# A change to a kernel

A Trainium2 kernel in raw Bass. Each change is traced through the code before it is run; then its result is given, and at the end why.

## The inputs

The reference program's inputs, by name, type and shape:

~~~text
x: float32 [64, 128, 128]
cond_1024: float32 [64, 128]
ctx_1024: float32 [64, 77, 128]
L0_xcond_w_ada: float32 [128, 1152]
L0_xcond_b_ada: float32 [1152]
L0_xcond_w_qkv: float32 [128, 384]
L0_xcond_b_qkv: float32 [384]
L0_xcond_w_so: float32 [128, 128]
L0_xcond_b_so: float32 [128]
L0_xcond_w_q: float32 [128, 128]
L0_xcond_b_q: float32 [128]
L0_xcond_w_kv: float32 [128, 256]
L0_xcond_b_kv: float32 [256]
L0_xcond_w_co: float32 [128, 128]
L0_xcond_b_co: float32 [128]
L0_xcond_w_m1: float32 [128, 1024]
L0_xcond_b_m1: float32 [1024]
L0_xcond_w_m2: float32 [512, 128]
L0_xcond_b_m2: float32 [128]
L1_xcond_W_mod: float32 [128, 768]
L1_xcond_b_mod: float32 [768]
L1_xcond_W_qkv: float32 [128, 384]
L1_xcond_b_qkv: float32 [384]
L1_xcond_W_proj: float32 [128, 128]
L1_xcond_b_proj: float32 [128]
L1_xcond_W_qc: float32 [128, 128]
L1_xcond_b_qc: float32 [128]
L1_xcond_W_kvc: float32 [128, 256]
L1_xcond_b_kvc: float32 [256]
L1_xcond_W_cproj: float32 [128, 128]
L1_xcond_b_cproj: float32 [128]
L1_xcond_W_mlp1: float32 [128, 512]
L1_xcond_b_mlp1: float32 [512]
L1_xcond_W_mlp2: float32 [512, 128]
L1_xcond_b_mlp2: float32 [128]
L2_xcond_adaln_w: float32 [128, 768]
L2_xcond_adaln_b: float32 [768]
L2_xcond_qkv_w: float32 [128, 384]
L2_xcond_qkv_b: float32 [384]
L2_xcond_sa_proj_w: float32 [128, 128]
L2_xcond_sa_proj_b: float32 [128]
L2_xcond_q_w: float32 [128, 128]
L2_xcond_q_b: float32 [128]
L2_xcond_kv_w: float32 [128, 256]
L2_xcond_kv_b: float32 [256]
L2_xcond_ca_proj_w: float32 [128, 128]
L2_xcond_ca_proj_b: float32 [128]
L2_xcond_fc1_w: float32 [128, 512]
L2_xcond_fc1_b: float32 [512]
L2_xcond_fc2_w: float32 [512, 128]
L2_xcond_fc2_b: float32 [128]
L3_xcond_ln_gamma: float32 [128]
L3_xcond_ln_beta: float32 [128]
L3_xcond_Wq: float32 [128, 128]
L3_xcond_Wk: float32 [128, 128]
L3_xcond_Wv: float32 [128, 128]
L3_xcond_router_W: float32 [384, 3]
L3_xcond_router_b: float32 [3]
L3_xcond_e_w1: float32 [3, 384, 256]
L3_xcond_e_b1: float32 [3, 256]
L3_xcond_e_w2: float32 [3, 256, 128]
L3_xcond_e_b2: float32 [3, 128]
L3_xcond_gate_w1: float32 [384, 128]
L3_xcond_gate_b1: float32 [128]
L3_xcond_gate_w2: float32 [128, 128]
L3_xcond_gate_b2: float32 [128]
L3_xcond_out_w: float32 [128, 128]
L3_xcond_out_b: float32 [128]
~~~

## The kernel

This version passes the check below. Parts that the changes do not touch are left out, as marked.

~~~python
from contextlib import ExitStack
from dataclasses import dataclass
import concourse.bass as bass
from concourse import mybir
F32 = mybir.dt.float32
F32R = mybir.dt.float32r
ALU = mybir.AluOpType
ACT = mybir.ActivationFunctionType
AX = mybir.AxisListType
B, T, C = 64, 128, 128
S = 77
H, D = 16, 8
WIN, SHIFT = 64, 32
HID = 512
G = 4
NG = B // G
GT = G * T
TOPK = 16
E = 3
RH = 2 * C
NEG = -3.0e38
SCALE = float(D) ** -0.5
BANK = 512
# ... lines 24 to 50 left out
def after(engine, sem, value):
    if isinstance(value, int) and value <= 0:
        return
    assert isinstance(value, int) or value.min_val > 0
    engine.wait_ge(sem, value)
# ... lines 56 to 58 left out
        engine.nop(nofuse=True)
class Resident:
    pass
def resident(nc, ctx):
    r = Resident()
    def sb(name, shape):
        return ctx.enter_context(nc.sbuf_tensor(name, shape, F32))
    r.x = sb("x_res", [T, B, C])
    r.ctxT = sb("ctxT", [C, B, S])
# ... lines 68 to 75 left out
    def W(name, c0=0, n=C):
        w = r.w3 if name in W3_WIDTH else r.w
        return w[:, W_AT[name] + c0:W_AT[name] + c0 + n]
    def bcol(name, k=0):
        return r.bias[:, B_AT[name] + k:B_AT[name] + k + 1]
    r.W, r.bcol = W, bcol
    return r
def setup_phase(nc, r, io):
    r.x_in = [nc.alloc_semaphore(f"x_in{k}") for k in range(4)]
    r.w_in = nc.alloc_semaphore("w_in")
    r.x_v, r.ctx_v = io["x"].rearrange("b t c -> t b c"), io["ctx"].rearrange("b s c -> s b c")
    with nc.cleanup_on_exit(), ExitStack() as ctx:
        def sb(name, shape):
            return ctx.enter_context(nc.sbuf_tensor(name, shape, F32))
        def sem(name):
            return nc.alloc_semaphore(name)
# ... lines 92 to 169 left out
            nc.tensor.matmul(modps[0:E, 3, 7 * B:8 * B], r.W("rw", 2 * E, E), r.condT[:, :],
                             start=True, stop=True).then_inc(mod_ps, 1)
# ... lines 172 to 180 left out
def attention_phase(nc, r, layer, kind):
    window, cross, topk = kind == "window", kind in ("cross", "topk"), kind == "topk"
    split = layer > 0
    keys = S if cross else T
    KW = keys + keys % 2 if split else keys
    NU = 2 if window else 4
# ... lines 187 to 189 left out
    rows = T if window else keys
# ... lines 191 to 212 left out
    with nc.cleanup_on_exit(), ExitStack() as ctx:
        tag = f"{kind}{layer}_"
        def sb(name, shape, dtype=F32):
            return ctx.enter_context(nc.sbuf_tensor(tag + name, shape, dtype))
        def ps(name, shape):
            return ctx.enter_context(nc.psum_tensor(tag + name, shape, F32))
        def sem(name):
            return nc.alloc_semaphore(tag + name)
# ... lines 221 to 229 left out
        if split:
            qT, kT = sb("qT", [C, 2, GT], F32R), sb("kT", [C, 2, G * KW], F32R)
        else:
            qT, kT = sb("qT", [C, 2, GT]), sb("kT", [C, 2, G * keys])
# ... lines 234 to 243 left out
        pT = sb("pT", [T, 2, BANK])
# ... lines 245 to 250 left out
        t_ps = ps("t", [T, 2, BANK])
        o_ps = ps("o", [T, 2, BANK])
        l_ps = ps("l", [T, BANK])
        r_ps = ps("r", [T, BANK])
        s_scores, s_max, s_dif, s_exp = sem("scores"), sem("max"), sem("dif"), sem("exp")
# ... lines 256 to 262 left out
        s_xT, s_hT, s_kps, s_kT, s_qps, s_qT = sem("xT"), sem("hT"), sem("kps"), sem("kT"), sem("qps"), sem("qT")
        s_vps, s_v = sem("vps"), sem("v")
# ... lines 265 to 417 left out
        def _(act):
# ... lines 419 to 430 left out
            def normalised_out(g):
                act.wait_ge(s_nrmT, g + 1)
                nc.scalar.copy(r.ctxnT[:, G * g:G * g + G, :],
                               l_ps[:, 0:G * S].rearrange("c (b s) -> c b s", s=S)).then_inc(s_nrm, 1)
            def modulate(g, bs=range(G)):
                if scale_at is None:
# ... lines 437 to 439 left out
                    nc.scalar.copy(hT[:, :], l_ps[:, :]).then_inc(s_hT, 1)
# ... lines 441 to 464 left out
            def keys_out(g, par):
                if split:
                    for q in range(4):
                        after(act, s_quarter[q], QB * g)
                    act.wait_ge(s_kps, g + 1)
                    nc.scalar.activation(kT[:, 0, :], l_ps[:, 0:G * KW], ACT.Identity, bias=bk
                                         ).then_inc(s_kT, 1)
                    return
                after(act, s_half1, HB * (g - 1))
                for q in range(4):
                    after(act, s_quarter[q], QB * (g - 1))
                act.wait_ge(s_kps, g + 1)
                nc.scalar.activation(kT[:, par, :], l_ps[:, 0:G * keys], ACT.Identity, bias=bk
                                     ).then_inc(s_kT, 1)
            def values_out(g, par):
                if topk:
                    act.wait_ge(s_vps, g + 1)
                    nc.scalar.copy(vp[0:keys, par, :, :, 0:D],
                                   l_ps[0:keys, :].rearrange("p (b h d) -> p b h d", b=G, d=D)).then_inc(s_v, 1)
            def queries_out(g, par):
# ... lines 485 to 488 left out
                act.wait_ge(s_qps, g + 1)
                nc.scalar.activation(qT[:, 0 if split else par, :], l_ps[:, :], ACT.Identity, bias=bq
                                     ).then_inc(s_qT, 1)
# ... lines 492 to 502 left out
            def body(i, par, first, units, pre, ln):
                for u in range(NS if units else PGT + 1):
                    c = lagged(u, LT, first, units)
                    if c is not None:
# ... lines 507 to 509 left out
                        nc.scalar.copy(pT[0:rows, c % 2, :], t_ps[0:rows, c % 2, :]).then_inc(s_pT, 1)
                    c = lagged(u, LO, first, units)
                    if c is not None and c % NU == NU - 1:
# ... lines 513 to 516 left out
                        nc.scalar.copy(oT[:, b % 2, :], o_ps[:, b % 2, 0:NU * T]).then_inc(s_oT, 1)
                    if units and topk:
                        n = NS * i + u
                        act.wait_ge(s_top, n + 1)
                        nc.scalar.activation(nmx[:, u % 2, :], top[:, u % 2, :, 0], ACT.Copy, scale=-SCALE
                                             ).then_inc(s_dif, 1)
                        after(act, s_probT, n - 3)
                        act.wait_ge(s_cut, n + 1)
                        act.wait_ge(s_dif, n + 1)
# ... lines 526 to 531 left out
                    if c is not None and not topk:
                        act.wait_ge(s_dif, NS * i + c + 1)
# ... lines 534 to 584 left out
        def _(dve):
# ... lines 586 to 640 left out
            def values_out(g, par, w):
                if topk:
                    return
                dve.wait_ge(s_vps, NV * g + w + 1)
                if window:
                    for a in range(2):
                        p0 = WIN * a
                        last = nc.vector.tensor_copy(
                            vp[p0:p0 + WIN, par, :, w, :, (D + 1) * a:(D + 1) * a + D],
                            l_ps[p0:p0 + WIN, :].rearrange("p (b h d) -> p b h d", b=G, d=2 * D)
                            [:, :, :, D * a:D * a + D])
                    last.then_inc(s_v, 1)
                else:
                    nc.vector.tensor_copy(vp[0:keys, par, :, :, 0:D],
                                          l_ps[0:keys, :].rearrange("p (b h d) -> p b h d", b=G, d=D)
                                          ).then_inc(s_v, 1)
            def max_and_difference(i, u):
# ... lines 658 to 665 left out
                nc.vector.tensor_tensor(prob[:, u % 4, :].rearrange("p (h k) -> p h k", h=HU), sc,
                                        m.broadcast_to([T, HU, cols // HU]), ALU.subtract).then_inc(s_dif, 1)
# ... lines 668 to 774 left out
        def _(pe):
            def transpose_context(g):
# ... lines 777 to 779 left out
                else:
                    pe.wait_ge(s_v, g)
# ... lines 782 to 785 left out
            def transpose_normalised(g):
                if g < 2:
                    pe.wait_ge(s_v, 2)
# ... lines 789 to 795 left out
            def transpose_xn(g):
# ... lines 797 to 805 left out
                last.then_inc(s_xT, 1)
            def project_keys(g):
                if cross:
                    pe.wait_ge(s_raw, g + 1)
                pe.wait_ge(s_hT, g + 1)
                nc.tensor.matmul(l_ps[:, 0:G * KW], wk, source[:, G * g:G * g + G, :] if cross else hT[:, :],
                                 start=True, stop=True).then_inc(s_kps, 1)
            def project_queries(g):
                pe.wait_ge(s_klo if split else s_kT, g + 1)
                nc.tensor.matmul(l_ps[:, :], wq, hT[:, :], start=True, stop=True).then_inc(s_qps, 1)
            def project_values(g, w):
                if w == 0:
                    pe.wait_ge(s_qlo if split else s_qT, g + 1)
                else:
                    pe.wait_ge(s_v, NV * g + w)
                for b in range(G):
                    if window:
                        for a in range(2):
                            last = nc.tensor.matmul(l_ps[WIN * a:WIN * a + WIN, b * C:(b + 1) * C],
                                                    hT[:, b * T + WIN * w:b * T + WIN * w + WIN], wv,
                                                    start=True, stop=True)
                    else:
                        lhs = source[:, G * g + b, :] if cross else hT[:, b * T:(b + 1) * T]
                        last = nc.tensor.matmul(l_ps[0:keys, b * C:(b + 1) * C], lhs, wv,
                                                start=True, stop=True)
                last.then_inc(s_vps, 1)
            def scores(i, u, par):
                n = NS * i + u
                if u == 0 and not split:
                    pe.wait_ge(s_qT, i + 1)
                if split and u == 0:
                    for q in range(4):
                        pe.wait_ge(s_quarter[q], QB * i + QB)
                if not split and u < NU:
                    for q in range(4 // NU * u, 4 // NU * (u + 1)):
                        pe.wait_ge(s_quarter[q], QB * i + QB)
                if u == NS // 2:
                    pe.wait_ge(s_half1, HB * i + HB)
                if topk:
                    after(pe, s_exp, n - 1)
                else:
                    after(pe, s_dif, n - 1)
                b, g = divmod(u, NU)
                if split:
                    last = product3(nc, s_ps[:, u % 2, 0:HU * KW],
                                    [r.qz[:, g, k, b * T:(b + 1) * T] for k in range(2)],
                                    [r.kbd[:, par, :, k, b * KW:(b + 1) * KW] for k in range(2)])
                elif window:
                    for w in range(2):
                        c0 = b * T + WIN * w
                        last = nc.tensor.matmul(s_ps[WIN * w:WIN * w + WIN, u % 2, 0:cols],
                                                qT[:, par, c0:c0 + WIN],
                                                r.kbd[:, HU * g:HU * g + HU, c0:c0 + WIN],
                                                start=True, stop=True)
                else:
                    last = nc.tensor.matmul(s_ps[:, u % 2, 0:cols], qT[:, par, b * T:(b + 1) * T],
                                            r.kbd[:, HU * g:HU * g + HU, b * keys:(b + 1) * keys],
                                            start=True, stop=True)
                last.then_inc(s_scores, 1)
# ... lines 865 to 872 left out
            def values_times_probs(i, c, par):
# ... lines 874 to 877 left out
                if c % NS == 0:
                    pe.wait_ge(s_v, NV * i + NV) if c == 0 else None
# ... lines 880 to 978 left out
def packed_attention_layer(nc, r, layer):
# ... lines 980 to 996 left out
    with nc.cleanup_on_exit(), ExitStack() as ctx:
        tag = f"attn{layer}_"
        def sb(name, shape, dtype=F32):
            return ctx.enter_context(nc.sbuf_tensor(tag + name, shape, dtype))
        def ps(name, shape):
            return ctx.enter_context(nc.psum_tensor(tag + name, shape, F32))
        def sem(name):
            return nc.alloc_semaphore(tag + name)
# ... lines 1005 to 1008 left out
        qT, kT = sb("qT", [C, 2, GT], F32R), sb("kT", [C, 2, GT], F32R)
# ... lines 1010 to 1012 left out
        pT = sb("pT", [T, 2, 2, BANK])
# ... lines 1014 to 1017 left out
        s_ps, t_ps = ps("s", [T, 2, BANK]), ps("t", [T, 2, BANK])
        o_ps, r_ps = ps("o", [T, BANK]), ps("r", [T, BANK])
        l_ps, f_ps = ps("l", [T, BANK]), ps("f", [T, BANK])
        s_init, s_zero = sem("init"), sem("zero")
        s_stats, s_mv, s_var, s_rstd, s_xn = sem("stats"), sem("mv"), sem("var"), sem("rstd"), sem("xn")
        s_xT, s_hT, s_kps, s_kT, s_klo = sem("xT"), sem("hT"), sem("kps"), sem("kT"), sem("klo")
        s_qps, s_qT, s_qlo, s_vps, s_v, s_ctx = sem("qps"), sem("qT"), sem("qlo"), sem("vps"), sem("v"), sem("ctx")
        s_kp, s_qp = [sem("kp0"), sem("kp1")], [sem("qp0"), sem("qp1")]
        s_qf = [sem("qf0"), sem("qf1")]
        s_scores, s_max, s_mhi, s_mlo = sem("scores"), sem("max"), sem("mhi"), sem("mlo")
# ... lines 1028 to 1039 left out
        def there(before, left, d):
            return -before <= d < left
# ... lines 1042 to 1049 left out
        def pack_queries(engine, g, buf):
            s_sent = s_qf if g < 2 else s_qp
            engine.wait_ge(s_qlo, g + 1)
            for gp in range(2):
                for p, part in enumerate((0, 1, 0)):
                    for h in (2 * gp, 2 * gp + 1):
                        engine.dma_start(r.qp[p:C:4, buf, h, :].bitcast(F32),
                                         qT[32 * h:32 * h + 32, part, :].bitcast(F32)).then_inc(s_sent[gp], 16)
                engine.dma_start(r.qp[3:C:4, buf, 2 * gp:2 * gp + 2, :].bitcast(F32),
                                 r.zero[:, :, :].broadcast_to([32, 2, GT])).then_inc(s_sent[gp], 16)
        @block.sync
        def _(sp):
            def pack_keys(g, buf):
# ... lines 1063 to 1065 left out
                for gp in range(2):
                    for p, part in enumerate((0, 0, 1)):
                        for h in (2 * gp, 2 * gp + 1):
                            sp.dma_start(r.kp[p:C:4, buf, h, 0:G * a.KW].bitcast(F32),
                                         kT[32 * h:32 * h + 32, part, 0:G * a.KW].bitcast(F32)).then_inc(s_kp[gp], 16)
# ... lines 1071 to 1079 left out
        def _(pool):
# ... lines 1081 to 1088 left out
            def stage_context(g):
                q = g - NG
                if q > 0:
                    pool.wait_ge(s_vps, g)
# ... lines 1093 to 1117 left out
        def _(act):
            def modulate(g, bs=range(G)):
                a, q = at(g)
                if a.cross:
                    if bs[-1] == G - 1:
                        act.wait_ge(s_xT, g + 1)
                        nc.scalar.copy(hT[:, :], l_ps[:, :]).then_inc(s_hT, 1)
# ... lines 1125 to 1133 left out
            def keys_out(g):
                for gp in range(2):
                    after(act, s_kp[gp], PK * g)
                act.wait_ge(s_kps, g + 1)
                a, _ = at(g)
                nc.scalar.activation(kT[:, 0, 0:G * a.KW], l_ps[:, 0:G * a.KW], ACT.Identity, bias=a.bk).then_inc(s_kT, 1)
            def queries_out(g):
                if g > 0:
                    queries_packed(act, g - 1)
                act.wait_ge(s_qps, g + 1)
                nc.scalar.activation(qT[:, 0, :], l_ps[:, :], ACT.Identity, bias=at(g)[0].bq).then_inc(s_qT, 1)
            def columns_out(g, b, has_max, has_out):
# ... lines 1146 to 1153 left out
                nc.scalar.copy(om[:, b % 2, :], o_ps[:, 0:OW]).then_inc(s_om, 1)
# ... lines 1155 to 1211 left out
        def _(dve):
# ... lines 1213 to 1237 left out
            def low_keys(g):
                a, _ = at(g)
                n = G * a.KW
                dve.wait_ge(s_kT, g + 1)
                nc.vector.scalar_tensor_tensor(kT[:, 1, 0:n], l_ps[:, 0:n], a.bk, kT[:, 0, 0:n].bitcast(F32),
                                               ALU.add, ALU.subtract).then_inc(s_klo, 1)
            def low_queries(g):
                dve.wait_ge(s_qT, g + 1)
                nc.vector.scalar_tensor_tensor(qT[:, 1, :], l_ps[:, :], at(g)[0].bq, qT[:, 0, :].bitcast(F32),
                                               ALU.add, ALU.subtract).then_inc(s_qlo, 1)
            def values_out(g, buf):
                after(dve, s_pv, NS * (g - 2))
                dve.wait_ge(s_vps, g + 1)
                keys = at(g)[0].keys
                vals = l_ps[0:keys, :].rearrange("p (b g c a d) -> p (b g) c a d", b=G, g=4, c=2, d=D)
                to = vp[0:keys, buf, :, :, :, :, :].rearrange("p b g c a d -> p (b g) c a d")
                for a in range(2):
                    last = nc.vector.tensor_copy(to[:, :, :, a, 9 * a:9 * a + D], vals[:, :, :, a, :])
                last.then_inc(s_v, 1)
# ... lines 1257 to 1343 left out
        def _(pe):
            def transpose_xn(g):
# ... lines 1346 to 1349 left out
                last.then_inc(s_xT, 1)
            def project_keys(g):
                a, q = at(g)
                if a.cross:
                    pe.wait_ge(s_ctx, 16 * q + 16)
                pe.wait_ge(s_hT, g + 1)
                nc.tensor.matmul(l_ps[:, 0:G * a.KW], a.wk, ctxs[:, :] if a.cross else hT[:, :],
                                 start=True, stop=True).then_inc(s_kps, 1)
            def project_queries(g):
                pe.wait_ge(s_klo, g + 1)
                nc.tensor.matmul(l_ps[:, :], at(g)[0].wq, hT[:, :], start=True, stop=True).then_inc(s_qps, 1)
            def project_values(g):
                pe.wait_ge(s_qlo, g + 1)
                a, _ = at(g)
                for b in range(G):
                    lhs = ctxs[:, b * a.KW:b * a.KW + S] if a.cross else hT[:, b * T:(b + 1) * T]
                    last = nc.tensor.matmul(l_ps[0:a.keys, b * C:(b + 1) * C], lhs, a.wv, start=True, stop=True)
                last.then_inc(s_vps, 1)
# ... lines 1368 to 1401 left out
            def values_times_probs(g, c, buf):
# ... lines 1403 to 1406 left out
                if c == 0:
                    pe.wait_ge(s_v, g + 1)
# ... lines 1409 to 1424 left out
            def keep_clock(g, buf, count):
                pe.wait_ge(s_v, min(g + 2, NT))
# ... lines 1427 to 1506 left out
def split_weights(nc, copy, engine, parts, w, done, base):
    copy(parts[:, 0, :], w).then_inc(done, 1)
    engine.wait_ge(done, base + 1)
    nc.vector.tensor_tensor(parts[:, 1, :], w, parts[:, 0, :].bitcast(F32), ALU.subtract).then_inc(done, 1)
def mlp_phase(nc, r, layer):
# ... lines 1512 to 1518 left out
    with nc.cleanup_on_exit(), ExitStack() as ctx:
        tag = f"mlp{layer}_"
        def sb(name, shape, dtype=F32):
            return ctx.enter_context(nc.sbuf_tensor(tag + name, shape, dtype))
        def ps(name, shape):
            return ctx.enter_context(nc.psum_tensor(tag + name, shape, F32))
        def sem(name):
            return nc.alloc_semaphore(tag + name)
# ... lines 1527 to 1531 left out
        half = sb("half", [C, 2, GT]) if swiglu else None
# ... lines 1533 to 1536 left out
        l_ps, y_ps, r_ps = ps("l", [C, BANK]), ps("y", [C, 2, BANK]), ps("r", [T, BANK])
        u_ps = ps("u", [C, 4, BANK])
        s_stats, s_mv, s_var, s_rstd, s_xn = sem("stats"), sem("mv"), sem("var"), sem("rstd"), sem("xn")
        s_xT, s_hT, s_hhi, s_hlo, s_pg, s_pgps, s_x = (
            sem(n) for n in ("xT", "hT", "hhi", "hlo", "pg", "pgps", "x"))
        s_w, s_zeroed = sem("w"), sem("zeroed")
        s_up, s_half, s_hid, s_hi, s_lo, s_down = (sem(n) for n in ("up", "half", "hid", "hi", "lo", "down"))
# ... lines 1544 to 1558 left out
        def _(pool):
# ... lines 1560 to 1578 left out
            def body(g, par, late, work, add, nxt, nxt2):
                for c in range(NC if work else 0):
# ... lines 1581 to 1583 left out
                    if swiglu or c < NC - 1:
                        pool.wait_ge(s_hi, n + 1)
                        nc.gpsimd.tensor_tensor(hid2[:, c, 1, :], hid[:, c % NB, :], hid2[:, c, 0, :].bitcast(F32),
                                                ALU.subtract).then_inc(s_lo, 1)
            iterations(pool, body, prologue)
        @block.vector
        def _(dve):
# ... lines 1591 to 1609 left out
            def split_h(g, par):
# ... lines 1611 to 1614 left out
                nc.vector.tensor_tensor(hT2[:, par, 1, :], hT[:, :], hT2[:, par, 0, :].bitcast(F32),
                                        ALU.subtract).then_inc(s_hlo, 1)
# ... lines 1617 to 1626 left out
            def body(g, par, late, work, add, nxt, nxt2):
                for c in range(NC if work or add else 0):
# ... lines 1629 to 1654 left out
                    if c == 3 and not swiglu:
                        dve.wait_ge(s_hi, n + 1)
                        after(dve, s_lo, n)
                        nc.vector.tensor_tensor(hid2[:, c, 1, :], hid[:, c % NB, :], hid2[:, c, 0, :].bitcast(F32),
                                                ALU.subtract).then_inc(s_lo, 1)
            iterations(dve, body, prologue)
        @block.scalar
        def _(act):
# ... lines 1663 to 1682 left out
            def body(g, par, late, work, add, nxt, nxt2):
                for c in range(NC):
# ... lines 1685 to 1690 left out
                    if swiglu and (work if c else late):
                        after(act, s_down, n - 4)
                        act.wait_ge(s_hid, n)
                        nc.scalar.copy(hid2[:, (c - 1) % NC, 0, :], hid[:, (c - 1) % NB, :]).then_inc(s_hi, 1)
# ... lines 1695 to 1705 left out
        def _(pe):
            def transpose_xn(g):
# ... lines 1708 to 1711 left out
                last.then_inc(s_xT, 1)
            def parts(w, c0):
                return [w[:, k, c0:c0 + C] for k in range(2)]
            def up(g, c, par):
# ... lines 1716 to 1721 left out
                if swiglu:
                    product3(nc, u_ps[:, (2 * c) % 4, :], parts(w1, c * C), x)
                    product3(nc, u_ps[:, (2 * c + 1) % 4, :], parts(w1, HID + c * C), x).then_inc(s_up, 1)
                else:
                    product3(nc, u_ps[:, c, :], parts(w1, c * C), x).then_inc(s_up, 1)
# ... lines 1727 to 1752 left out
def refine_phase(nc, r, io, split):
    K4 = G * S
    NK = 1 + 2 * E
    NU = (1 + 2 * E) * 2 * C
    scale = float(C) ** -0.5
    with nc.cleanup_on_exit(), ExitStack() as ctx:
        tag = "refine_"
        def sb(name, shape, dtype=F32):
            return ctx.enter_context(nc.sbuf_tensor(tag + name, shape, dtype))
        def ps(name, shape):
            return ctx.enter_context(nc.psum_tensor(tag + name, shape, F32))
        def sem(name):
            return nc.alloc_semaphore(tag + name)
# ... lines 1766 to 1771 stand in the diff
        ones, diag, arb = sb("ones", [E, T]), sb("diag", [E, B, E]), sb("arb", [T, B, E])
        stats, mv = sb("stats", [T, G, 6]), sb("mv", [T, G, 2])
        vareps, rstd = sb("vareps", [T, G]), sb("rstd", [T, G])
        xn = sb("xn", [T, G, C])
        nx, ev = sb("nx", [C, 2 if split else 3, GT]), sb("ev", [C, 2, GT])
# ... lines 1777 to 1783 stand in the diff
        rl, rmx, rdif, rexp = sb("rl", [T, G, E]), sb("rmx", [T, G]), sb("rdif", [T, G, E]), sb("rexp", [T, G, E])
        rden2, rrd, probs = sb("rden2", [T, G]), sb("rrd", [T, G]), sb("probs", [T, G, E])
        g1 = sb("g1", [C, GT])
        th, routed, y = sb("th", [T, G, C]), sb("routed", [T, 2, G, C]), sb("y", [T, 2, G, C])
        eo, acc = sb("eo", [T, 2, E * C]), sb("acc", [T, 2, 2, C])
        hid = r.w3[:, 0:2 * E * GT].rearrange("c (k t) -> c k t", t=GT)
        assert W_AT["g1"] >= 2 * E * GT or not split
        if not split:
            hid = sb("hid", [C, 2 * E, GT])
        l_ps, s_ps, t_ps, g_ps = ps("l", [C, BANK]), ps("s", [T, BANK]), ps("t", [C, BANK]), ps("g", [T, BANK])
        u_ps, e_ps = ps("u", [C, 2, BANK]), ps("e", [T, 2, BANK])
        s_w3, s_rows, s_const = sem("w3"), sem("rows"), sem("const")
        s_w1hi, s_w1lo = sem("w1hi"), sem("w1lo")
# ... lines 1797 to 1804 stand in the diff
        s_tps, s_pT, s_eps, s_ev = sem("tps"), sem("pT"), sem("eps"), sem("ev")
        s_rps, s_rl, s_rmax, s_rdif, s_rexp, s_rsum, s_rrd, s_probs = (
# ... lines 1807 to 1812 left out
        def there(g):
            return 0 <= g < NG
        def by_batch(ap, n):
# ... lines 1816 to 1831 stand in the diff
            sp.wait_ge(s_w3, 16)
            sp.wait_ge(s_rows, 32)
# ... lines 1834 to 1836 left out
        def _(pool):
# ... lines 1838 to 1840 left out
            def evidence_low(g):
                pool.wait_ge(s_evhi, g + 1)
                nc.gpsimd.tensor_tensor(evs[:, g % 2, 1, :], ev[:, g % 2, :], evs[:, g % 2, 0, :].bitcast(F32),
                                        ALU.subtract).then_inc(s_evlo, 1)
            def normalised_low(g):
                pool.wait_ge(s_nxhi, g + 1)
                nc.gpsimd.tensor_tensor(nxs[:, g % 3, 1, :], nx[:, g % 2, :], nxs[:, g % 3, 0, :].bitcast(F32),
                                        ALU.subtract).then_inc(s_nxlo, 1)
            def prepare():
                nc.gpsimd.memset(ones[:, :], 1.0).then_inc(s_const, 1)
                nc.gpsimd.tensor_copy(b2bc[:, :, :], r.bias[:, B_AT["b2"]:B_AT["b2"] + E]
                                      .rearrange("c (e a) -> c e a", a=1).broadcast_to([C, E, C])).then_inc(s_b2bc, 1)
                pool.wait_ge(s_rows, 32)
# ... lines 1854 to 1864 stand in the diff
                pool.wait_ge(s_d, g + 1)
                nc.gpsimd.tensor_tensor(y[:, p], routed[:, p], r.x[:, G * g:G * g + G, :], ALU.add).then_inc(s_y, 1)
            for i in range(-3, NG + 1):
# ... lines 1868 to 1873 left out
                if split and there(i + 1):
                    evidence_low(i + 1)
                if split and there(i + 2):
# ... lines 1877 to 1880 left out
        def _(dve):
# ... lines 1882 to 1891 left out
            def apply(g):
                after(dve, s_xT, g)
                dve.wait_ge(s_rstd, g + 1)
                for b in range(G):
                    last = nc.vector.tensor_scalar(xn[:, b:b + 1, :], r.x[:, G * g + b:G * g + b + 1, :],
                                                   mv[:, b, 0:1], rstd[:, b:b + 1], ALU.subtract, ALU.mult)
# ... lines 1898 to 1900 left out
                nc.vector.tensor_copy(evs[:, g % 2, 0, :], ev[:, g % 2, :]).then_inc(s_evhi, 1)
            def normalised_high(g):
# ... lines 1903 to 1912 stand in the diff
                dve.wait_ge(s_max, g + 1)
                nc.vector.tensor_tensor(by_batch(dif[:, :], S), by_batch(s_ps[:, 0:K4], S),
                                        spread(mx[:, :], S), ALU.subtract).then_inc(s_dif, 1)
            def softmax(g):
                dve.wait_ge(s_exp, g + 1)
                nc.vector.tensor_reduce(den[:, :], by_batch(prob[:, :], S), AX.X, ALU.add).then_inc(s_den, 1)
# ... lines 1919 to 1922 left out
                nc.vector.tensor_tensor(by_batch(pn[:, :], S), by_batch(prob[:, :], S),
                                        spread(rden[:, :], S), ALU.mult).then_inc(s_pn, 1)
            def router_difference(g):
                dve.wait_ge(s_rps, g + 1)
                if g == 0:
                    dve.wait_ge(s_arb, 1)
# ... lines 1929 to 1943 left out
            def prepare():
                nc.vector.tensor_tensor(
                    diag[:, :, :], r.anchor_rt[:, :].rearrange("e (b a) -> e b a", a=1).broadcast_to([E, B, E]),
                    r.ident[0:E, 0:E].rearrange("e (a k) -> e a k", a=1).broadcast_to([E, B, E]), ALU.mult
                    ).then_inc(s_diag, 1)
            def prepared():
                dve.wait_ge(s_prep, 1)
                for k in range(NK):
                    bias = r.bcol("e1", k) if k < 2 * E else r.bcol("g1")
                    last = nc.vector.tensor_scalar(anchor[:, k, :], e_ps[:, 0, k * B:(k + 1) * B], bias, None, ALU.add)
                last.then_inc(s_anchor, 1)
                dve.wait_ge(s_const, 2)
                nc.vector.scalar_tensor_tensor(
                    b2t[:, :, :], e_ps[:, 1, 0:E * C].rearrange("t (e c) -> t e c", e=E), 0.5,
# ... lines 1958 to 1963 stand in the diff
                    dve.wait_ge(s_rows, 32)
                dve.wait_ge(s_gps, g + 1)
                nc.vector.tensor_tensor(th[:, :, :], g_ps[:, :].rearrange("t (b c) -> t b c", b=G),
# ... lines 1967 to 1993 left out
            for i in range(-3, NG):
# ... lines 1995 to 1998 left out
                if split and there(i + 1):
# ... lines 2000 to 2002 left out
                if there(i + 1):
                    router_difference(i + 1)
# ... lines 2005 to 2011 stand in the diff
                if there(i):
                    gate_bias(i)
# ... lines 2014 to 2025 left out
        def _(act):
            def normalised(g):
                if not split:
                    after(act, s_up, NK * (g - 2))
# ... lines 2030 to 2038 stand in the diff
            def weights_out(g):
                act.wait_ge(s_tps, g + 1)
                nc.scalar.copy(pT[:, :], t_ps[0:S, :]).then_inc(s_pT, 1)
            def evidence_out(g):
                act.wait_ge(s_eps, g + 1)
                nc.scalar.copy(ev[:, g % 2, :], t_ps[:, :]).then_inc(s_ev, 1)
            def exponentials(g):
                after(act, s_pn, g)
                act.wait_ge(s_dif, g + 1)
# ... lines 2048 to 2055 left out
            def hidden(g, k):
# ... lines 2057 to 2059 left out
                out = g1 if k == 0 else hid[:, k - 1]
                for b in range(G):
                    at = G * g + b
                    last = nc.scalar.activation(
                        out[:, b * T:(b + 1) * T], u_ps[:, (NK * g + k) % 2, b * T:(b + 1) * T], ACT.Silu,
                        bias=anchor[:, 2 * E if k == 0 else k - 1, at:at + 1])
# ... lines 2066 to 2082 stand in the diff
                    hidden(i, 0)
                if mid:
                    weights_out(i + 1)
# ... lines 2086 to 2089 left out
                if now:
                    hidden(i, 2)
                if new:
# ... lines 2093 to 2100 stand in the diff
                    queries_out(i + 2)
                if now:
                    hidden(i, 5)
                    hidden(i, 6)
                if new:
# ... lines 2106 to 2110 left out
                if i == -2:
                    prepare()
                    prepared()
# ... lines 2114 to 2169 stand in the diff
                                     r.W("e1", (e * 3 + 2) * RH + c * C), r.condT[:, :], start=True, stop=True)
                nc.tensor.matmul(e_ps[:, 0, 2 * E * B:NK * B], r.W("g1", 2 * C), r.condT[:, :], start=True, stop=True)
                for k in range(2 * E):
                    nc.tensor.matmul(u_ps[:, k // 4, k % 4 * C:(k % 4 + 1) * C], r.W("e2", k * C), r.W("ow"),
                                     start=True, stop=True)
                pe.wait_ge(s_b2bc, 1)
                for e in range(E):
                    nc.tensor.matmul(e_ps[:, 1, e * C:(e + 1) * C], b2bc[:, e, :], r.W("ow"), start=True, stop=True)
                pe.wait_ge(s_const, 1)
                pe.wait_ge(s_diag, 1)
                nc.tensor.matmul(g_ps[:, 0:B * E], ones[:, :], diag[:, :, :], start=True, stop=True
                                 ).then_inc(s_prep, 1)
            def up(g, k):
                n = NK * g + k
                if n == 0:
# ... lines 2185 to 2190 stand in the diff
                    w = ("g1", 0, C) if k == 0 else ("e1", ((k - 1) // 2) * 3 * RH + (k - 1) % 2 * C, RH)
                    nc.tensor.matmul(bank, r.W(w[0], w[1]), nx[:, g % NXB, :], start=True, stop=False)
                    nc.tensor.matmul(bank, r.W(w[0], w[1] + w[2]), ev[:, g % 2, :], start=False, stop=True
# ... lines 2194 to 2197 left out
                a = E * 2 * RH if k == 0 else (k - 1) // 2 * 2 * RH + (k - 1) % 2 * C
                d = C if k == 0 else RH
                product3(nc, bank, [w1s[:, p, a:a + C] for p in range(2)],
# ... lines 2201 to 2205 left out
            def gate(g):
                after(pe, s_rl, min(g + 2, NG))
                pe.wait_ge(s_hid, NK * g + 1)
                for b in range(G):
                    last = nc.tensor.matmul(g_ps[:, b * C:(b + 1) * C], g1[:, b * T:(b + 1) * T], r.W("g2"),
                                            start=True, stop=True)
                last.then_inc(s_gps, 1)
            def down(g, b):
# ... lines 2214 to 2217 left out
                for k in range(2 * E):
                    if b == 0:
                        pe.wait_ge(s_hid, NK * g + 2 + k)
# ... lines 2221 to 2226 stand in the diff
                    up(i, 0)
                if mid:
                    transpose_weights(i + 1)
# ... lines 2230 to 2235 left out
                if new:
                    transpose_xn(i + 2)
                if now:
# ... lines 2239 to 2254 stand in the diff
                    scores(i + 2)
                if i == -2:
                    prepare()
# ... lines 2258 to 2261 left out
def build(nc, io):
    with ExitStack() as ctx:
        r = resident(nc, ctx)
        with ExitStack() as first:
            r.ctxnT = first.enter_context(nc.sbuf_tensor("ctxnT", [C, B, S], F32))
            with (nc.sbuf_tensor("kbd", [C, H, GT], F32) as r.kbd, nc.sbuf_tensor("ctx_rstd", [S, B], F32) as r.ctx_rstd,
# ... lines 2268 to 2280 left out
def packed(inputs):
    import numpy as np
    def a(name):
        return np.asarray(inputs[name])
    def rows(w):
        n = w.shape[0] // C
        return w.reshape(n, C, w.shape[1]).transpose(1, 0, 2).reshape(C, n * w.shape[1])
    def columns(*vectors):
        return np.concatenate([v.reshape(-1, C) for v in vectors]).T
    L0, L1, L2, L3 = "L0_xcond_", "L1_xcond_", "L2_xcond_", "L3_xcond_"
    e_w1, e_w2 = a(L3 + "e_w1"), a(L3 + "e_w2")
    matrices = {
        "qkv0": a(L0 + "w_qkv"), "so0": a(L0 + "w_so"), "q0": a(L0 + "w_q"), "kv0": a(L0 + "w_kv"),
        "co0": a(L0 + "w_co"), "m1_0": a(L0 + "w_m1"), "m2_0": rows(a(L0 + "w_m2")),
        "qkv1": a(L1 + "W_qkv"), "so1": a(L1 + "W_proj"), "q1": a(L1 + "W_qc"), "kv1": a(L1 + "W_kvc"),
# ... lines 2296 to 2302 stand in the diff
    }
    vectors = {
        "mod": columns(a(L0 + "b_ada"), a(L1 + "b_mod"), a(L2 + "adaln_b")),
# ... lines 2306 to 2314 left out
        "gamma": columns(a(L3 + "ln_gamma")), "beta": columns(a(L3 + "ln_beta")),
# ... lines 2316 to 2339 left out
~~~

## The check

Each version is built for the chip and then run in the instruction-level simulator with its race detector on. The run must end, and the outputs must be finite and agree with the reference within bounds. A version can fail by a data race, a semaphore race, a deadlock, NaN or inf, wrong values, a read of memory that it has not written, or a refusal by the build. The simulator fills memory that was never written with NaN and refuses most reads of bytes that still belong to an earlier tile.

## Change 1, to the kernel above

~~~diff
--- before.py
+++ after.py
@@ -1766,6 +1766,7 @@
         r.w3 = sb("weights3", [C, sum(W3_WIDTH.values())])
         w1s = sb("w1s", [C, 2, NU], F32R) if split else None
         w2ow = sb("w2ow", [C, 2 * E, C])
+        wqk, wr = sb("wqk", [C, C]), sb("wr", [C, E])
         b2bc, b2t = sb("b2bc", [C, E, C]), sb("b2t", [T, E, C])
         obh, g2b = sb("obh", [T, C]), sb("g2b", [T, C])
         anchor = sb("anchor", [C, NK, B])
@@ -1777,7 +1778,7 @@
         nxs = sb("nxs", [C, 3, 2, GT], F32R) if split else None
         evs = sb("evs", [C, 2, 2, GT], F32R) if split else None
         NXB = 2 if split else 3
-        qT, kT, v = sb("qT", [C, GT]), sb("kT", [C, K4]), sb("v", [S, G, C])
+        qT, v = sb("qT", [C, GT]), sb("v", [S, 3, G, C])
         mx, dif, prob, pn = sb("mx", [T, G]), sb("dif", [T, K4]), sb("prob", [T, K4]), sb("pn", [T, K4])
         den, rden = sb("den", [T, G]), sb("rden", [T, G])
         pT = sb("pT", [S, GT])
@@ -1797,8 +1798,9 @@
         s_b2bc, s_diag, s_prep, s_anchor, s_w2ow, s_b2t, s_arb = (
             sem(n) for n in ("b2bc", "diag", "prep", "anchor", "w2ow", "b2t", "arb"))
         s_stats, s_mv, s_var, s_rstd, s_xn = sem("stats"), sem("mv"), sem("var"), sem("rstd"), sem("xn")
-        s_xT, s_nx, s_kps, s_kT, s_qps, s_qT, s_vps, s_v = (
-            sem(n) for n in ("xT", "nx", "kps", "kT", "qps", "qT", "vps", "v"))
+        s_xT, s_nx, s_qps, s_qT = (sem(n) for n in ("xT", "nx", "qps", "qT"))
+        s_vin = [sem("vin0"), sem("vin1"), sem("vin2")]
+        s_qkps, s_wqk, s_fold, s_fhi, s_flo, s_wr = (sem(n) for n in ("qkps", "wqk", "fold", "fhi", "flo", "wr"))
         s_nxhi, s_nxlo, s_evhi, s_evlo = sem("nxhi"), sem("nxlo"), sem("evhi"), sem("evlo")
         s_scores, s_max, s_dif, s_exp, s_den, s_rden, s_pn = (
             sem(n) for n in ("scores", "max", "dif", "exp", "den", "rden", "pn"))
@@ -1816,16 +1818,29 @@
             return ap.rearrange("p (b k) -> p b k", k=n)
         def spread(ap, n):
             return ap.rearrange("p (b a) -> p b a", a=1).broadcast_to([T, G, n])
-        e1_parts = r.W("e1", 0, E * 3 * RH).rearrange("c (e n) -> c e n", e=E)[:, :, 0:2 * RH]
+        e1_first = r.W("e1", 0, E * 3 * RH).rearrange("c (e n) -> c e n", e=E)[:, :, 0:RH]
+        def up_part(p, half):
+            return w1s[:, p, 0:E * 2 * RH].rearrange("c (e n) -> c e n", e=E)[:, :, half * RH:half * RH + RH]
+        def folded():
+            yield t_ps[:, :].rearrange("c (e n) -> c e n", e=2), [up_part(p, 1)[:, 0:2] for p in range(2)]
+            yield u_ps[:, 1:2, 2 * C:2 * C + RH], [up_part(p, 1)[:, 2:3] for p in range(2)]
+            yield g_ps[:, B * E:B * E + C], [w1s[:, p, E * 2 * RH + C:NU] for p in range(2)]
         @block.sync
         def _(sp):
+            def load_values(g):
+                sp.dma_start(v[:, g % 3], r.ctx_v[:, G * g:G * g + G, :]).then_inc(s_vin[g % 3], 16)
             sp.dma_start(r.w3[:, :], io["weights3"]).then_inc(s_w3, 16)
             sp.dma_start(g2b[:, :], io["gate_b2"].rearrange("(a n) -> a n", a=1).broadcast_to([T, C])
                          ).then_inc(s_rows, 16)
             sp.dma_start(obh[:, :], io["out_b"].rearrange("(a n) -> a n", a=1).broadcast_to([T, C])
                          ).then_inc(s_rows, 16)
+            for g in range(3):
+                load_values(g)
             for g in range(NG):
                 p = g % 2
+                if there(g + 3):
+                    sp.wait_ge(s_eps, g + 1)
+                    load_values(g + 3)
                 sp.wait_ge(s_y, g + 1)
                 sp.dma_start(out_v[SHIFT:T, G * g:G * g + G, :], y[0:T - SHIFT, p]).then_inc(s_store[p], 16)
                 sp.dma_start(out_v[0:SHIFT, G * g:G * g + G, :], y[T - SHIFT:T, p]).then_inc(s_store[p], 16)
@@ -1854,11 +1869,11 @@
                 nc.gpsimd.tensor_scalar(obh[:, :], obh[:, :], 0.5, None, ALU.mult).then_inc(s_const, 1)
             def weights_low():
                 pool.wait_ge(s_w1hi, 2)
-                nc.gpsimd.tensor_tensor(w1s[:, 1, 0:E * 2 * RH].rearrange("c (e n) -> c e n", e=E), e1_parts,
-                                        w1s[:, 0, 0:E * 2 * RH].bitcast(F32).rearrange("c (e n) -> c e n", e=E),
-                                        ALU.subtract).then_inc(s_w1lo, 1)
-                nc.gpsimd.tensor_tensor(w1s[:, 1, E * 2 * RH:NU], r.W("g1", 0, 2 * C),
-                                        w1s[:, 0, E * 2 * RH:NU].bitcast(F32), ALU.subtract).then_inc(s_w1lo, 1)
+                nc.gpsimd.tensor_tensor(up_part(1, 0), e1_first, up_part(0, 0).bitcast(F32), ALU.subtract
+                                        ).then_inc(s_w1lo, 1)
+                nc.gpsimd.tensor_tensor(w1s[:, 1, E * 2 * RH:E * 2 * RH + C], r.W("g1", 0, C),
+                                        w1s[:, 0, E * 2 * RH:E * 2 * RH + C].bitcast(F32), ALU.subtract
+                                        ).then_inc(s_w1lo, 1)
             def output(g):
                 p = g % 2
                 after(pool, s_store[p], 16 * (g - p))
@@ -1903,10 +1918,6 @@
                 after(dve, s_up, NK * (g - 2))
                 dve.wait_ge(s_nx, g + 1)
                 nc.vector.tensor_copy(nxs[:, g % 3, 0, :], nx[:, g % 2, :]).then_inc(s_nxhi, 1)
-            def values_out(g):
-                dve.wait_ge(s_vps, g + 1)
-                nc.vector.tensor_copy(v[:, :, :], l_ps[0:S, :].rearrange("p (b c) -> p b c", b=G)
-                                      ).then_inc(s_v, 1)
             def difference(g):
                 dve.wait_ge(s_scores, g + 1)
                 nc.vector.tensor_reduce(mx[:, :], by_batch(s_ps[:, 0:K4], S), AX.X, ALU.max).then_inc(s_max, 1)
@@ -1958,6 +1969,9 @@
                     obh[:, :].rearrange("t (a c) -> t a c", a=1).broadcast_to([T, E, C]), ALU.mult, ALU.add
                     ).then_inc(s_b2t, 1)
                 nc.vector.tensor_copy(arb[:, :, :], by_batch(g_ps[:, 0:B * E], E)).then_inc(s_arb, 1)
+                for k, (product, parts) in enumerate(folded()):
+                    dve.wait_ge(s_fhi, k + 1)
+                    nc.vector.tensor_tensor(parts[1], product, parts[0].bitcast(F32), ALU.subtract).then_inc(s_flo, 1)
             def gate_bias(g):
                 after(dve, s_d, g)
                 if g == 0:
@@ -2005,7 +2019,6 @@
                 if split and there(i + 2):
                     normalised_high(i + 2)
                 if there(i + 2):
-                    values_out(i + 2)
                     difference(i + 2)
                 if i == -2:
                     prepared()
@@ -2030,9 +2043,6 @@
                 act.wait_ge(s_xT, g + 1)
                 nc.scalar.activation(nx[:, g % NXB, :], l_ps[:, :], ACT.Identity,
                                      scale=r.bcol("gamma"), bias=r.bcol("beta")).then_inc(s_nx, 1)
-            def keys_out(g):
-                act.wait_ge(s_kps, g + 1)
-                nc.scalar.copy(kT[:, :], l_ps[:, 0:K4]).then_inc(s_kT, 1)
             def queries_out(g):
                 act.wait_ge(s_qps, g + 1)
                 nc.scalar.copy(qT[:, :], l_ps[:, :]).then_inc(s_qT, 1)
@@ -2066,17 +2076,21 @@
                 last.then_inc(s_hid, 1)
             def prepare():
                 act.wait_ge(s_w3, 16)
-                if split:
-                    nc.scalar.copy(w1s[:, 0, 0:E * 2 * RH].rearrange("c (e n) -> c e n", e=E), e1_parts
-                                   ).then_inc(s_w1hi, 1)
-                    nc.scalar.copy(w1s[:, 0, E * 2 * RH:NU], r.W("g1", 0, 2 * C)).then_inc(s_w1hi, 1)
+                nc.scalar.copy(up_part(0, 0), e1_first).then_inc(s_w1hi, 1)
+                nc.scalar.copy(w1s[:, 0, E * 2 * RH:E * 2 * RH + C], r.W("g1", 0, C)).then_inc(s_w1hi, 1)
             def prepared():
+                act.wait_ge(s_fold, 1)
+                for product, parts in folded():
+                    nc.scalar.copy(parts[0], product).then_inc(s_fhi, 1)
+                nc.scalar.copy(wr[:, :], g_ps[:, B * E + C:B * E + C + E]).then_inc(s_wr, 1)
                 act.wait_ge(s_prep, 1)
                 for n in range(2):
                     w = 4 if n == 0 else 2 * E - 4
                     nc.scalar.activation(w2ow[:, 4 * n:4 * n + w, :],
                                          u_ps[:, n, 0:w * C].rearrange("c (k n) -> c k n", n=C), ACT.Copy, scale=0.5
                                          ).then_inc(s_w2ow, 1)
+            act.wait_ge(s_qkps, 1)
+            nc.scalar.copy(wqk[:, :], t_ps[:, 0:C]).then_inc(s_wqk, 1)
             for i in range(-2, NG):
                 now, mid, new = there(i), there(i + 1), there(i + 2)
                 if now:
@@ -2093,8 +2107,6 @@
                     normalised(i + 2)
                 if now:
                     hidden(i, 3)
-                if new:
-                    keys_out(i + 2)
                 if now:
                     hidden(i, 4)
                 if new:
@@ -2114,56 +2126,60 @@
         @block.tensor
         def _(pe):
             def transpose_xn(g):
-                after(pe, s_v, g)
+                after(pe, s_qT, g)
                 pe.wait_ge(s_xn, g + 1)
                 for b in range(G):
                     last = nc.tensor.transpose(l_ps[:, b * T:(b + 1) * T], xn[:, b, :], r.ident[:, :])
                 last.then_inc(s_xT, 1)
-            def project_keys(g):
+            def project_queries(g):
                 pe.wait_ge(s_nx, g + 1)
-                nc.tensor.matmul(l_ps[:, 0:K4], r.W("k3"), r.ctxT[:, G * g:G * g + G, :], start=True, stop=True
-                                 ).then_inc(s_kps, 1)
-            def project_queries(g):
-                pe.wait_ge(s_kT, g + 1)
-                nc.tensor.matmul(l_ps[:, :], r.W("q3"), nx[:, g % NXB, :], start=True, stop=True).then_inc(s_qps, 1)
-            def project_values(g):
+                if g == 0:
+                    pe.wait_ge(s_wqk, 1)
+                nc.tensor.matmul(l_ps[:, :], wqk[:, :], nx[:, g % NXB, :], start=True, stop=True).then_inc(s_qps, 1)
+            def scores(g):
+                after(pe, s_dif, g)
                 pe.wait_ge(s_qT, g + 1)
                 for b in range(G):
-                    last = nc.tensor.matmul(l_ps[0:S, b * C:(b + 1) * C], r.ctxT[:, G * g + b, :], r.W("v3"),
-                                            start=True, stop=True)
-                last.then_inc(s_vps, 1)
-            def scores(g):
-                after(pe, s_dif, g)
-                for b in range(G):
                     last = nc.tensor.matmul(s_ps[:, b * S:(b + 1) * S], qT[:, b * T:(b + 1) * T],
-                                            kT[:, b * S:(b + 1) * S], start=True, stop=True)
+                                            r.ctxT[:, G * g + b, :], start=True, stop=True)
                 last.then_inc(s_scores, 1)
             def transpose_weights(g):
                 after(pe, s_ev, g)
+                if g == 0:
+                    pe.wait_ge(s_flo, 1)
                 pe.wait_ge(s_pn, g + 1)
                 for b in range(G):
                     last = nc.tensor.transpose(t_ps[0:S, b * T:(b + 1) * T], pn[:, b * S:(b + 1) * S], r.ident[:, :])
                 last.then_inc(s_tps, 1)
             def evidence(g):
-                pe.wait_ge(s_v, g + 1)
+                pe.wait_ge(s_vin[g % 3], 16 * (g // 3) + 16)
                 pe.wait_ge(s_pT, g + 1)
                 for b in range(G):
-                    last = nc.tensor.matmul(t_ps[:, b * T:(b + 1) * T], v[:, b, :], pT[:, b * T:(b + 1) * T],
+                    last = nc.tensor.matmul(t_ps[:, b * T:(b + 1) * T], v[:, g % 3, b, :], pT[:, b * T:(b + 1) * T],
                                             start=True, stop=True)
                 last.then_inc(s_eps, 1)
             def router(g):
                 if g == 0:
                     pe.wait_ge(s_arb, 1)
+                    pe.wait_ge(s_wr, 1)
+                    pe.wait_ge(s_flo, 3)
                 after(pe, s_tg, g - 1)
                 pe.wait_ge(s_ev, g + 1)
                 for b in range(G):
                     nc.tensor.matmul(g_ps[:, b * E:(b + 1) * E], nx[:, g % NXB, b * T:(b + 1) * T], r.W("rw", 0, E),
                                      start=True, stop=False)
                     last = nc.tensor.matmul(g_ps[:, b * E:(b + 1) * E], ev[:, g % 2, b * T:(b + 1) * T],
-                                            r.W("rw", E, E), start=False, stop=True)
+                                            wr[:, :], start=False, stop=True)
                 last.then_inc(s_rps, 1)
             def prepare():
                 pe.wait_ge(s_w3, 16)
+                pe.wait_ge(s_wqk, 1)
+                for e in range(E):
+                    out = t_ps[:, e * RH:(e + 1) * RH] if e < 2 else u_ps[:, 1, 2 * C:2 * C + RH]
+                    nc.tensor.matmul(out, r.W("v3"), r.W("e1", (e * 3 + 1) * RH, RH), start=True, stop=True)
+                nc.tensor.matmul(g_ps[:, B * E:B * E + C], r.W("v3"), r.W("g1", C), start=True, stop=True)
+                nc.tensor.matmul(g_ps[:, B * E + C:B * E + C + E], r.W("v3"), r.W("rw", E, E), start=True, stop=True
+                                 ).then_inc(s_fold, 1)
                 for k in range(2 * E):
                     e, c = divmod(k, 2)
                     nc.tensor.matmul(e_ps[:, 0, k * B:(k + 1) * B],
@@ -2185,6 +2201,7 @@
                     pe.wait_ge(s_w2ow, 2)
                     if split:
                         pe.wait_ge(s_w1lo, 2)
+                        pe.wait_ge(s_flo, 3)
                 after(pe, s_hid, n - 1)
                 bank = u_ps[:, n % 2, :]
                 if not split:
@@ -2221,6 +2238,7 @@
                     last = nc.tensor.matmul(e_ps[:, b % 2, k // 2 * C:(k // 2 + 1) * C], hid[:, k, b * T:(b + 1) * T],
                                             w2ow[:, k, :], start=(k % 2 == 0), stop=(k % 2 == 1))
                 last.then_inc(s_dps, 1)
+            nc.tensor.matmul(t_ps[:, 0:C], r.W("q3"), r.W("k3"), start=True, stop=True).then_inc(s_qkps, 1)
             for i in range(-2, NG):
                 now, mid, new = there(i), there(i + 1), there(i + 2)
                 if now:
@@ -2239,16 +2257,12 @@
                     up(i, 3)
                 if mid:
                     router(i + 1)
-                if new:
-                    project_keys(i + 2)
                 if now:
                     up(i, 4)
                 if new:
                     project_queries(i + 2)
                 if now:
                     up(i, 5)
-                if new:
-                    project_values(i + 2)
                 if now:
                     up(i, 6)
                 if new:
@@ -2296,7 +2310,7 @@
         "co1": a(L1 + "W_cproj"), "m1_1": a(L1 + "W_mlp1"), "m2_1": rows(a(L1 + "W_mlp2")),
         "qkv2": a(L2 + "qkv_w"), "so2": a(L2 + "sa_proj_w"), "q2": a(L2 + "q_w"), "kv2": a(L2 + "kv_w"),
         "co2": a(L2 + "ca_proj_w"), "m1_2": a(L2 + "fc1_w"), "m2_2": rows(a(L2 + "fc2_w")),
-        "q3": a(L3 + "Wq"), "k3": a(L3 + "Wk"), "v3": a(L3 + "Wv"), "rw": rows(a(L3 + "router_W")),
+        "q3": a(L3 + "Wq").T, "k3": a(L3 + "Wk").T, "v3": a(L3 + "Wv").T, "rw": rows(a(L3 + "router_W")),
         "e1": np.concatenate([rows(w) for w in e_w1], axis=1),
         "e2": np.concatenate([w[c * C:(c + 1) * C].T for w in e_w2 for c in range(RH // C)], axis=1),
         "g1": rows(a(L3 + "gate_w1")), "g2": a(L3 + "gate_w2"), "ow": a(L3 + "out_w"),
~~~

### Trace

1. Hunks in order.
- Adds SBUF `wqk` [128,128], `wr` [128,3]; drops `kT`; `v` becomes [77,3,4,128].
- Drops `s_kps, s_kT, s_vps, s_v`; adds `s_vin[0..2]`, `s_qkps, s_wqk, s_fold, s_fhi, s_flo, s_wr`.
- `e1_first`, `up_part`, `folded()`: products in `t_ps[:, 0:512]`, `u_ps[:, 1, 256:512]`, `g_ps[:, 192:320]`. SP loads `v` from `ctx_v`.
- Pool `weights_low`: first halves only.
- DVE: `values_out` removed; `prepared` gains three subtracts from the folded products.
- ACT: `keys_out` removed; `prepare` loses `if split`; `prepared` gains three copies and the `wr` copy; `wqk` copy before the loop.
- PE: `transpose_xn` waits `s_qT`; key and value projections removed; `scores` reads `ctxT`; `evidence` reads `v[:, g % 3]`; `router` reads `wr`; `prepare` gains five fold matmuls; `up` waits `s_flo`; a `q3`·`k3` matmul before the loop.
- Host: `q3, k3, v3` transposed.

2. Algebra. `matmul(t_ps, W("q3"), W("k3"))` gives (Wqᵀ)ᵀ·Wkᵀ = Wq·Wkᵀ = `wqk`. Then `qT` = wqkᵀ·nx = Wk·Wqᵀ·nx, and scores = qTᵀ·ctxT = nxᵀ·Wq·Wkᵀ·ctxT, the old product. The fold gives Wv·e1 block 1, at column (3e+1)·256 = 256, 1024, 1792. The old copy put e1 columns 256:512 of each expert in that half. `g1` at C and `rw` at E match too. The removed `keys_out` and `values_out` copies carried no bias. The values agree.

3. Is `W("q3")` loaded before the new first matmul? It stands before the PE loop with no wait, and `pe.wait_ge(s_w3, 16)` comes only in `prepare`. `W` picks `r.w3 if name in W3_WIDTH`. The old order at i = -2 ran `project_keys(0)` with `W("k3")`, `project_queries(0)` and `project_values(0)` before `prepare()`, behind only `s_nx`, `s_kT`, `s_qT`. ACT ran `normalised(0)` before its own `s_w3` wait. So no printed chain put those reads after `s_w3`, which points to the resident `r.w`. `W3_WIDTH` itself is left out; the printed lines show no fault here.

4. `v` ring. NG = 16. SP loads groups 0, 1, 2 into slots 0, 1, 2. At g = 0 it waits `s_eps >= 1` and reloads slot 0 with group 3. `evidence(3)` waits `s_vin[0] >= 32`; `evidence(15)` waits `s_vin[0] >= 96`, from loads 0, 3, …, 15, six times 16. Each slot has one DMA in flight, since load g+3 follows `s_eps >= g+1`, which follows the wait on load g. Load 3 precedes `sp.wait_ge(s_y, 1)`, and `evidence(3)` comes later than `y(0)` needs, so no cycle forms.

5. `l_ps` after the removals. `transpose_xn(g)` waits `s_qT >= g`, the ACT read of group g-1. `project_queries(g)` waits `s_nx >= g+1`. `project_values` took its `s_qT` wait along, and `scores` now has `pe.wait_ge(s_qT, g + 1)`. For `qT` reuse: `queries_out(g+1)` waits `s_qps >= g+2`, a matmul issued after `scores(g)`. The Trainium skill, page "TensorE: Matmul & The Clock Gate", states that matmuls end in program order, which orders this.

6. `t_ps`. PE writes columns 0:128, ACT reads after `s_qkps >= 1`, PE overwrites after `s_wqk >= 1`. ACT's first fold copy follows `s_fold`, DVE's follows `s_fhi >= 1`, and `transpose_weights(0)` waits `s_flo >= 1`. After `s_fold` the printed matmuls of `prepare` name `e_ps`, `u_ps`, `g_ps` only. The bank passes from one engine to the next by semaphore each time.

7. `u_ps` bank 1. `u_ps` is [128,2,512]; index 1 is one 2 KiB bank.
- PE fold, e = 2: writes `u_ps[:, 1, 256:512]`, before `s_fold`.
- PE then continues in `prepare` with no wait: seven matmuls to `e_ps`, then `u_ps[:, k // 4, k % 4 * C:...]`. k = 4 writes bank 1 columns 0:128, k = 5 columns 128:256.
- ACT: `act.wait_ge(s_fold, 1)`, then copy 1 from `t_ps`, copy 2 from `u_ps[:, 1:2, 256:512]`. `act.wait_ge(s_prep, 1)` stands only after these copies.

Does anything order ACT's read against the k = 4, 5 writes? PE's waits after `s_fold` are `s_b2bc`, `s_const`, `s_diag`, all placed after k = 5, and none is raised by ACT's copies. ACT waits only on `s_fold`, raised before those writes. The columns are disjoint, but all 128 partitions of one bank are shared. The Trainium skill, page "PSUM — Partial Sum Buffer", states that two engines on one bank and quadrant collide even at different addresses, and that guards go by bank. This pair is unordered: a bank conflict.

8. `g_ps`, a single bank.
- PE folds write 192:320 and 320:323, then `s_fold`.
- The last matmul of `prepare` writes `g_ps[:, 0:192]` and raises `s_prep`.
- ACT reads 192:320 (copy 3) and 320:323 (`wr`) between `s_fold` and its `s_prep` wait.

After `s_fold`, that PE write waits on `s_b2bc`, `s_const` and `s_diag` only, so it is unordered against both ACT reads. DVE adds another pair: `tensor_copy(arb, g_ps[:, 0:B * E])` follows `s_prep`, with no wait on `s_fhi` or `s_wr`. Its third subtract follows `s_fhi >= 3`, and ACT's next instruction is the `wr` copy from the same bank. The same page lists read against read among the colliding pairs.

9. DVE against ACT on `u_ps` bank 1. DVE's second subtract reads 256:512 after `s_prep` and `s_fhi >= 2`. ACT's n = 1 `w2ow` activation reads bank 1 columns 0:256 after `s_prep`, with no wait on `s_flo`. This is a further unordered same-bank pair, met later than step 7.

10. Written-bits and later writers. The k = 4 matmul with `start=True` clears bits over the bank, not data, so the folded data in 256:512 stays readable. `up` at n = 0 waits `s_w2ow >= 2` and `s_flo >= 3`; `router(0)` waits `s_arb`, `s_wr`, `s_flo >= 3`. Those overwrites are ordered.

11. Counts and operands. `s_w1hi` and `s_w1lo` still reach 2, `s_fhi` and `s_flo` 3. `w1s` is covered: ACT and Pool write halves 0 and 1536:1664, the folds write halves 1 and 1664:1792. Shapes match: [128,2,256], [128,1,256], [128,128]. Each DVE subtract has one PSUM input. Pool touches no PSUM. `w1s` is None without `split`; the call that sets `split` is left out. SBUF grows by 4096 bytes for `v`, 524 for the weights, less 1232 for `kT`; the total cannot be formed.

12. Weighing. No deadlock, count error or algebra fault follows from the printed lines. The lack of order in steps 7 to 9 holds on every schedule, though the bytes are disjoint and only the bank is shared. The first met is ACT's read of `u_ps` bank 1 against PE's k = 4, 5 writes, then the `g_ps` pairs. A detector that goes by bytes alone would let the version through. The forecast is a data race by PSUM bank conflict.

Verdict before the run: it fails with a data race (chance of passing: 24 in 100).

### Result

The version failed with a data race.

~~~text
PsumBankConflict: PSUM bank conflict (core 0): PE WRITE(refine_u) and the earlier Activation READ(refine_u) both use PSUM bank 5, partitions 0-31, and nothing orders them: the earlier instruction is Activation instruction #4961 and engine PE is only synchronized with Activation instructions through #4956.
Prior Instruction I-66181 : ACT TensorCopy out=[dt.float32r@refine_w1s_set+1280:[[3584, 128], [1, 256]]] in=[dt.float32@refine_u_set+768:[[1024, 128], [1, 256]]]  update:S[refine_fhi]++1
Current Instruction I-67030 :  PE Matmult out=[dt.float32@refine_u_set+512:[[1024, 128], [1, 128]]] in=[dt.float32@refine_weights3_set+3584:[[3712, 128], [1, 128]], dt.float32@refine_weights3_set+2816:[[3712, 128], [1, 128]]] start_tensor_calc=True stop_tensor_calc=True tile_size=(128, 128) tile_position=(0, 0) 
~~~

## Trying a fix

Step 7 found it: #4961 is ACT's `s_fhi` copy reading `u_ps[:, 1:2, 256:512]`, and I-67030 is PE's k = 4 write; PE's knowledge stops at #4956. PE needs `s_wr` there, which also closes step 8; step 9 needs ACT to await `s_flo`.

~~~diff
--- before.py
+++ after.py
@@ -2087,4 +2087,5 @@
                 for n in range(2):
                     w = 4 if n == 0 else 2 * E - 4
+                    after(act, s_flo, 2 * n)
                     nc.scalar.activation(w2ow[:, 4 * n:4 * n + w, :],
                                          u_ps[:, n, 0:w * C].rearrange("c (k n) -> c k n", n=C), ACT.Copy, scale=0.5
@@ -2186,4 +2187,5 @@
                                      r.W("e1", (e * 3 + 2) * RH + c * C), r.condT[:, :], start=True, stop=True)
                 nc.tensor.matmul(e_ps[:, 0, 2 * E * B:NK * B], r.W("g1", 2 * C), r.condT[:, :], start=True, stop=True)
+                pe.wait_ge(s_wr, 1)
                 for k in range(2 * E):
                     nc.tensor.matmul(u_ps[:, k // 4, k % 4 * C:(k % 4 + 1) * C], r.W("e2", k * C), r.W("ow"),
~~~

`s_wr` follows all four ACT reads, so PE's later writes, and through `s_prep` DVE's reads, come after them. ACT's second `w2ow` read now follows DVE's second subtract. No cycle shows: ACT's fold copies need only `s_fold`, and DVE's subtracts need `s_prep` and `s_fhi`, both raised before ACT's new wait. No count or space changes. The remaining risk is a second fault in the unprinted lines or the values. Chance of passing: 85 in 100.

The patched version passed the check.

The pass confirms that the two waits close the reported pair and leave nothing else that the check reports; neither wait was tested alone, and the patched version was not run on a chip. It cures the fault and keeps the fold. It gives up some overlap: the k = 0 to 3 matmuls, in the other `u_ps` bank, now also wait for `s_wr`. The wait on `s_wr` in `router` is now redundant.

## Why change 1 failed

The rule, from the Trainium skill page "PSUM — Partial Sum Buffer": two engines on one bank and quadrant must be ordered, even at different columns. In the original kernel the printed `u_ps` reads of ACT's `prepared` followed `act.wait_ge(s_prep, 1)`, raised by the last matmul of `prepare`.

On a chip (not run), an overlap in time would raise `PSUM_COLLISION` and could give ACT wrong data, per that page.

The trace in hindsight. Step 7 decided it.

The message settles step 12's doubt: for two engines in PSUM the detector goes by bank and quadrant, not by bytes. Step 3 rested on the left-out `W3_WIDTH`. The message gives `weights3` a row of 3712 = 2304 + 768 + 384 + 128 + 128 (`e1`, `e2`, `g1`, `g2`, `ow`), so `q3` and `k3` likely lie outside it. Step 11 left `split` open; I-66181 writes `refine_w1s`, so it is set. The pairs of steps 8 and 9 were not reported, and the patched version orders them.

To carry over. When a change adds an access to a PSUM bank, even in spare columns, check that every access by another engine to the same bank and quadrant, reads included, is ordered against it.
